# Graph layers with layer norms, ending in adjacency-weighted multi-head attention

A Trainium2 kernel in raw Bass, and a series of changes to it. Each change is traced through the code, then its result is given.

The kernel walks over batch elements of 1024 nodes by 256 features and runs four graph layers, each closed by a layer norm. Most large products are split into high and low float32r parts and formed by TensorE as three matmuls, with ScalarE writing the high part and VectorE the remainder. In the last layer 64 units (8 query tiles by 8 heads) pass through scores, masking on VectorE, exponentials on ScalarE, transposes, and a context product summed in PSUM. The attention buffers `pt_0`, `pt_1`, `c_f` to `rbc` and `xr` share one 32 KiB range per partition with `xt_hi`, `xt_lo`, `u_hi` and `u_lo`. Every engine has its own program, and counting semaphores, most of them with per-element offsets, order the engines and the DMA transfers.

## The inputs

The reference program's inputs, by name, type and shape:

~~~text
x: float32 [8, 1024, 256]
adj: float32 [8, 1024, 1024]
L0_gnn_W: float32 [256, 512]
L1_gnn_Wv: float32 [256, 256]
L1_gnn_bv: float32 [256]
L1_gnn_aw: float32 [512, 1]
L1_gnn_ab: float32 [1]
L1_gnn_Wk: float32 [3, 256, 256]
L1_gnn_bk: float32 [3, 256]
L2_gnn_W1: float32 [256, 256]
L2_gnn_b1: float32 [256]
L2_gnn_W2: float32 [256, 256]
L2_gnn_b2: float32 [256]
L2_gnn_W3: float32 [256, 256]
L2_gnn_b3: float32 [256]
L3_gnn_Wq: float32 [256, 256]
L3_gnn_bq: float32 [256]
L3_gnn_Wk: float32 [256, 256]
L3_gnn_bk: float32 [256]
L3_gnn_Wv: float32 [256, 256]
L3_gnn_bv: float32 [256]
L3_gnn_Wo: float32 [256, 256]
L3_gnn_bo: float32 [256]
~~~

## The kernel

This version passes the check below. Parts that the changes do not touch are left out, as marked.

~~~python
from contextlib import ExitStack
import concourse.bass as bass
from concourse import mybir
F32 = mybir.dt.float32
F32R = mybir.dt.float32r
ALU = mybir.AluOpType
ACT = mybir.ActivationFunctionType
AX = mybir.AxisListType
P = 128
def build_program(nc: bass.Bass, d: dict, out: bass.AP):
    B, N, F = d["x"].shape
    NT = N // P
    FT = F // P
    HALVES = N // 512
    TPH = NT // HALVES
    H = 8
    HD = F // H
    G = P // HD
    UNITS = NT * H
    EPS_DEG, EPS_ROW, EPS_LN = 1e-6, 1e-12, 1e-5
    SLOPE = 0.2
    LAG = 2
    QSCALE = 2.0 * HD ** -0.5
    STACK = 3 * HD
    COPIES = 2 * G * HALVES
    W_L0X, W_L0G, W_K0, W_K1, W_K2, W_G1, W_G2, W_G3, W_Q, W_K, W_V, W_O = range(12)
    BLOCKS = NT // 2
    PAIRS = NT // 2
# ... lines 29 to 33 left out
    TP_ORDER = TP_L0 + TP_L1 + sum([x_units(layer, half) for layer in (2, 3) for half in range(HALVES)], [])
    tp = {unit: n for n, unit in enumerate(TP_ORDER)}
    TP_UNITS = len(TP_ORDER)
    def banks_of(n, unit):
        if n < len(TP_L0):
            return ((4, 5, 2, 3)[n % 4],)
        if unit[0] == "al":
            return ((6, 7), (4, 5))[unit[1] % 2]
        return (4 + n % 2,)
    BANKS = [banks_of(n, unit) for n, unit in enumerate(TP_ORDER)]
    FREED = [max([m + 1 for m in range(n) if set(BANKS[m]) & set(BANKS[n])], default=0) for n in range(TP_UNITS)]
    QK = [(1, 0, 0), (1, 1, 0), (0, 0, 0), (1, 0, 1), (1, 1, 1), (0, 1, 0), (0, 0, 1), (0, 1, 1)]
    PR_ORDER = ([("g", k) for k in range(PAIRS)] + [("layer 0", t) for t in range(NT)] +
# ... lines 47 to 51 left out
    PR_UNITS = len(PR_ORDER)
# ... lines 53 to 55 left out
    x3_d = nc.dram_tensor("x3_spill", [NT, P, F], F32, kind="Internal").ap()
    t_d = nc.dram_tensor("t_spill", [2, NT, P, N], F32, kind="Internal").ap()
    with ExitStack() as ctx:
        def sb(name, shape, dt=F32, stack=ctx):
            return stack.enter_context(nc.sbuf_tensor(name, shape, dt))
        def sem(name):
            return ctx.enter_context(nc.semaphore(name))
# ... lines 63 to 108 left out
            st_bb = sb("st_bb", [P, 2, FT, P], F32, s)
            st_bk = sb("st_bk", [3, F], F32, s)
            st_row = sb("st_row", [1, 2, F], F32, s)
            st_ab = sb("st_ab", [1, 2], F32, s)
        ctx.enter_context(nc.sbuf_tensor("t_area", [P, 2 * NT * N], F32))
        with ExitStack() as s:
            xt_hi = sb("xt_hi", [P, FT, N], F32R, s)
            xt_lo = sb("xt_lo", [P, FT, N], F32R, s)
            u_hi = sb("u_hi", [P, NT * F], F32R, s)
            u_lo = sb("u_lo", [P, NT * F], F32R, s)
        RSLOTS, P0SLOTS, P1SLOTS = 3, 7, 8
        with ExitStack() as s:
            c_f = sb("c_f", [P, 2, P], F32, s)
            c_hi = sb("c_hi", [P, 2, P], F32R, s)
            c_lo = sb("c_lo", [P, 2, P], F32R, s)
            rbc = sb("rbc", [P, 2, P], F32, s)
            pt_1 = sb("pt_1", [P, P1SLOTS - 2, TPH, P], F32, s)
            pt_0 = sb("pt_0", [P, P0SLOTS, TPH, P], F32, s)
            xr = sb("xr", [P, 2, F], F32, s)
        ctx.enter_context(nc.sbuf_tensor("u_area", [P, 4 * NT * F], F32))
        with ExitStack() as s:
            r = sb("r", [P, RSLOTS, N], F32, s)
            pt_2 = sb("pt_2", [P, 2, TPH, P], F32, s)
        with ExitStack() as s:
            al_area = sb("al_area", [P, 4, N], F32, s)
        with ExitStack() as s:
            sj_row = sb("sj_row", [P, N], F32, s)
            ev = sb("ev", [P, 2, N], F32, s)
        with ExitStack() as s:
            qk0_hi = sb("qk0_hi", [P, 2, N], F32R, s)
            qk0_lo = sb("qk0_lo", [P, 2, N], F32R, s)
        with ExitStack() as s:
            y = sb("y", [P, 4, F], F32, s)
        ctx.enter_context(nc.sbuf_tensor("r_area", [P, 4 * N], F32))
        ps = ctx.enter_context(nc.psum_tensor("ps", [P, 8, 512], F32))
        ACC, TP, PR = 0, 4, 6
        uh = u_hi[:, :].rearrange("p (t f) -> p t f", f=F)
        ul = u_lo[:, :].rearrange("p (t f) -> p t f", f=F)
        f32 = lambda ap: ap.bitcast(F32)
        al = lambda t: al_area[:, 1 + t % 3, :]
        def p_half(u, half):
            if half == 0:
                return pt_0[:, u % P0SLOTS, :, :]
            k = (u + P1SLOTS - 2) % P1SLOTS
            return pt_1[:, k, :, :] if k < P1SLOTS - 2 else pt_2[:, k - (P1SLOTS - 2), :, :]
        set_in = sem("set_in")
        set_const = sem("set_const")
        set_pe = sem("set_pe")
        set_act = sem("set_act")
        set_dve = sem("set_dve")
        adj_in = [sem(f"adj_in{t}") for t in range(NT)]
        x_in = [sem(f"x_in{h}") for h in range(2)]
        passed = sem("passed")
        drained = sem("drained")
        t_out = sem("t_out")
        t_in = [sem(f"t_in{k}") for k in range(BLOCKS)]
# ... lines 165 to 221 left out
        def tp_bank(n):
            return ps[:, BANKS[n][0], :]
        def nth(b, per, n):
            return b * per + n
        def qk_place(part, staged, kept):
            ft, m, half = part
            return (staged[:, m * N + half * 512:m * N + (half + 1) * 512] if ft == 1 else
                    kept[:, m, half * 512:(half + 1) * 512])
        def copies_place(n):
            h, m, half = n // 4, n // 2 % 2, n % 2
            return (q_stack, k_stack)[m][0:STACK, h, half * 512:(half + 1) * 512]
        def tp_x(layer, half):
            return tp["x", layer, half, 0]
        def tp_a(layer, j):
            return tp["adj", j, 0]
        def al_pair(t):
            first = BANKS[tp["al", t]][0]
            return ps[:, first:first + 2, :].rearrange("p h (j i) -> p (h j) i", i=P)
        AF_L0, AF_P2, AF_C1, AF_C2, AF_C3, AF_PER = 0, NT, 2 * NT, 2 * NT + 4, 2 * NT + 8, 3 * NT + 8
        U_G, U_V, U_Z, U_C, U_PER = 0, 4, 4 + PAIRS, 4 + 2 * PAIRS, 4 + 5 * PAIRS
        LN_PER = 4 * NT
        block = ctx.enter_context(nc.Block())
        @block.sync
        def _(sp):
# ... lines 246 to 264 left out
            for h in range(2):
                sp.dma_start(xn[:, TPH * h:TPH * (h + 1), :], x_d[0, :, TPH * h:TPH * (h + 1), :]).then_inc(x_in[h], 16)
            for t in range(NT):
                sp.dma_start(adjn[:, t, :], adj_d[0, t]).then_inc(adj_in[t], 16)
            def element(b, last):
# ... lines 270 to 274 left out
                for k in range(BLOCKS):
                    at = slice(2 * k * P, 2 * (k + 1) * P)
                    sp.wait_ge(acc_full, nth(b, AF_PER, AF_P2 + 2 * k + 2))
                    for n, kept in enumerate((t_hi, t_lo)):
                        sp.dma_start(f32(kept[:, :, at]), t_d[n, :, :, at].rearrange("j p n -> p j n")).then_inc(t_in[k], 16)
                for t in range(NT):
                    sp.wait_ge(ln_done, nth(b, LN_PER, 2 * NT + t + 1))
                    sp.dma_start(x3_d[t], xn[:, t, :]).then_inc(spilled, 16)
                for g in range(G):
                    rows = slice(HD * g, HD * (g + 1))
                    for n in range(2):
                        if g == 0:
                            sp.wait_ge(pr_free, nth(b, PR_UNITS, pr["qk", (1, n, 1)] + 1))
                        at = slice(n * N, (n + 1) * N)
                        hi, lo = f32(u_hi[rows, at]), f32(u_lo[rows, at])
                        stack = q_stack if n == 0 else k_stack
                        for part, src in enumerate((hi, hi, lo) if n == 0 else (lo, hi, hi)):
                            sp.dma_start(f32(stack[HD * part:HD * (part + 1), G + g, :]), src).then_inc(stacked[g], 16)
                for g in range(G):
                    sp.wait_ge(stacked[g], nth(b, 16 * 6, 16 * 6))
                for t in range(NT):
                    if t == 0:
                        sp.wait_ge(spilled, nth(b, 16 * NT, 16 * NT))
                    if t >= 2:
                        store(b, t - 2)
                        sp.wait_ge(out_done[t % 2], nth(b, 8 * NT, 16 * (t // 2)))
                    sp.dma_start(xr[:, t % 2, :], x3_d[t]).then_inc(xr_in[t % 2], 16)
                    if not last:
                        sp.wait_ge(masked, nth(b, UNITS, H * (t + 1)))
                        sp.dma_start(adjn[:, t, :], adj_d[b + 1, t]).then_inc(adj_in[t], 16)
                if not last:
                    sp.wait_ge(ctx_done, nth(b, 2 * NT, 2 * NT))
                    for h in range(2):
                        sp.dma_start(xn[:, TPH * h:TPH * (h + 1), :],
                                     x_d[b + 1, :, TPH * h:TPH * (h + 1), :]).then_inc(x_in[h], 16)
                store(b, NT - 2)
                store(b, NT - 1)
# ... lines 312 to 314 left out
            def store(b, t):
                sp.wait_ge(ln_done, nth(b, LN_PER, 3 * NT + t + 1))
                sp.dma_start(out_d[b, t], xr[:, t % 2, :]).then_inc(out_done[t % 2], 16)
            sp.sem_inc(xr_free, 1)
            for b in range(B):
                element(b, b == B - 1)
        SET_LOADS = 16 * (1 + 1 + 3 + 5 + 2 + 2 + 4 + 4)
        @block.gpsimd
        def _(pool):
# ... lines 324 to 331 left out
            def layer_norm(b, layer):
                for t in range(NT):
                    norm_tile(b, layer, t)
# ... lines 335 to 345 left out
            for b in range(B):
# ... lines 347 to 349 left out
                for u in range(UNITS + 13):
# ... lines 351 to 356 left out
                    if u >= 14 and (u - 14) % H == 0 and (u - 14) // H < NT:
                        qt = (u - 14) // H
                        pool.wait_ge(xr_in[qt % 2], nth(b, 8 * NT, 16 * (qt // 2 + 1)))
                        pool.tensor_tensor(xr[:, qt % 2, :], xr[:, qt % 2, :], bias_o[:, :], ALU.add).then_inc(xr_biased, 1)
                    if u < UNITS:
                        pool.wait_ge(masked, nth(b, UNITS, u + 1))
                        if u >= 4:
                            pool.wait_ge(exp_done, nth(b, UNITS, u - 3))
                        pool.tensor_tensor(nmax[:, u % 4:u % 4 + 1], zero[:, :], mmax[:, u % 4:u % 4 + 1],
                                           ALU.subtract).then_inc(neg_max, 1)
        @block.tensor
        def _(pe):
            def three(dst, a_hi, a_lo, b_hi, b_lo, first, last, check=False):
                pe.matmul(dst, a_hi, b_hi, start=first, stop=False, skip_group_check=check)
                pe.matmul(dst, a_hi, b_lo, start=False, stop=False, skip_group_check=check)
                return pe.matmul(dst, a_lo, b_hi, start=False, stop=last, skip_group_check=check)
# ... lines 373 to 403 left out
            def tp_wait(b, n):
                if FREED[n]:
                    pe.wait_ge(tp_free, nth(b, TP_UNITS, FREED[n]))
# ... lines 407 to 430 left out
            def transpose_alpha(b, t):
                pe.wait_ge(al_ready, nth(b, NT, t + 1))
                if t == 0:
                    pe.wait_ge(pr_free, nth(b, PR_UNITS, pr["si", 1] + 1))
                tp_wait(b, tp["al", t])
                for j in range(NT):
                    last = pe.transpose(al_pair(t)[:, j, :], al(t)[:, j * P:(j + 1) * P], ident)
                last.then_inc(tp_full, 1)
            def project(dst, w, rows, a_hi=xt_hi, a_lo=xt_lo):
                for ft in range(FT):
                    last = three(dst, a_hi[:, ft, rows * P:(rows + 1) * P], a_lo[:, ft, rows * P:(rows + 1) * P],
                                 w_hi[:, w, ft, :], w_lo[:, w, ft, :], ft == 0, ft == FT - 1)
                return last
            def pr_bank(b, n):
                if n >= 2 and PR_ORDER[n - 2][0] == "z":
                    pe.wait_ge(pr_act, nth(b, NT + PAIRS, NT + PR_ORDER[n - 2][1] + 1))
                elif n >= 2 and PR_ORDER[n - 2][0] == "layer 0":
                    pe.wait_ge(pr_act, nth(b, NT + PAIRS, PR_ORDER[n - 2][1] + 1))
                elif n >= 2:
                    pe.wait_ge(pr_free, nth(b, PR_UNITS, n - 1))
                return ps[:, PR + n % 2, :]
            def project_pairs(b, name, w, rows_ready, pairs=range(PAIRS)):
                for k in pairs:
                    pe.wait_ge(*rows_ready(k))
                    dst = pr_bank(b, pr[name, k])
                    for s in range(2):
                        last = project(dst[:, s * F:(s + 1) * F], w, 2 * k + s)
                    last.then_inc(pr_full, 1)
            def rows_wait(b, name, j):
                if j % 2 == 0:
                    if name == "z":
                        pe.wait_ge(u_ready, nth(b, PAIRS, j // 2 + 1))
                    else:
                        pe.wait_ge(pr_free, nth(b, PR_UNITS, pr[name, j // 2] + 1))
            def transposed_product(dst, ft, j, half, first, last):
                return three(dst, uh[:, j, ft * P:(ft + 1) * P], ul[:, j, ft * P:(ft + 1) * P],
                             t_hi[:, j, half * 512:(half + 1) * 512], t_lo[:, j, half * 512:(half + 1) * 512],
                             first, last)
            def repeated(w, ft):
                return w[:, ft, 0:1].broadcast_to([P, P])
            def si_columns(b, half):
                dst = pr_bank(b, pr["si", half])
                for t in range(TPH):
                    rows = slice((TPH * half + t) * P, (TPH * half + t + 1) * P)
                    for ft in range(FT):
                        for part in (xt_hi, xt_lo):
                            last = pe.matmul(dst[:, 2 * t:2 * t + 2], part[:, ft, rows], wsi_pair[:, ft, :],
                                             start=(ft == 0 and part is xt_hi), stop=(ft == FT - 1 and part is xt_lo))
                last.then_inc(pr_full, 1)
            def xt_wait(b, layer):
                return lambda k: (tp_free, nth(b, TP_UNITS, tp_x(layer, k // (PAIRS // 2)) + 2))
            def row_product(b, t, af):
# ... lines 483 to 493 left out
            def stack_copies(b, n):
                h, m, half = n // 4, n // 2 % 2, n % 2
                if n >= 4:
                    pe.wait_ge(copies_dve if n % 2 else copies_act, nth(b, COPIES // 2, n // 2 - 1))
                at = slice(half * 512, (half + 1) * 512)
                block = lambda k, count: placer[:, (4 * h + k) * HD:(4 * h + k + count) * HD]
                dst = ps[0:STACK, ACC + n % 4, :]
                if m == 0:
                    pe.matmul(dst, block(2, 3), qk0_hi[:, 0, at], start=True, stop=False)
                    last = pe.matmul(dst, block(0, 3), qk0_lo[:, 0, at], start=False, stop=True)
                else:
                    pe.matmul(dst, block(1, 3), qk0_hi[:, 1, at], start=True, stop=False)
                    last = pe.matmul(dst, block(3, 3), qk0_lo[:, 1, at], start=False, stop=True)
                last.then_inc(copies_full, 1)
            def scores(b, u):
                qt, h = divmod(u, H)
                if u == 0:
                    pe.wait_ge(copies_act, nth(b, COPIES // 2, COPIES // 2))
                    pe.wait_ge(copies_dve, nth(b, COPIES // 2, COPIES // 2))
                if G <= u < 2 * G:
                    pe.wait_ge(stacked[u - G], nth(b, 16 * 6, 16 * 6))
                if u >= 2:
                    pe.wait_ge(masked, nth(b, UNITS, u - 1))
                for half in range(HALVES):
                    last = pe.matmul(ps[:, 2 * (u % 2) + half, :], q_stack[0:STACK, h, qt * P:(qt + 1) * P],
                                     k_stack[0:STACK, h, half * 512:(half + 1) * 512], start=True, stop=True)
                last.then_inc(s_full, 1)
            def transpose_p(b, u):
                pe.wait_ge(exp_done, nth(b, UNITS, u + 1))
                for half in range(HALVES):
                    if u >= 1:
                        pe.wait_ge(p_dve if half == 0 else p_act, nth(b, UNITS, u))
                    for t in range(TPH):
                        last = pe.transpose(ps[:, TP + half, t * P:(t + 1) * P],
                                            r[:, u % RSLOTS, (TPH * half + t) * P:(TPH * half + t + 1) * P], ident)
                    last.then_inc(p_full, 1)
            def context(b, grp, part):
                qt, g = divmod(grp, 2)
                if part == 0:
                    pe.wait_ge(p_dve, nth(b, UNITS, G * grp + G))
                    if grp == 0:
                        pe.wait_ge(pr_free, nth(b, PR_UNITS, PR_UNITS))
                    elif g == 0:
                        pe.wait_ge(c_raw, nth(b, NT, qt))
                else:
                    pe.wait_ge(p_act, nth(b, UNITS, G * grp + G))
                for kt in range(TPH * part, TPH * (part + 1)):
                    for hh in range(G):
                        h = g * G + hh
                        last = pe.matmul(ps[HD * hh:HD * (hh + 1), 6, g * P:(g + 1) * P],
                                         xn[:, kt, h * HD:(h + 1) * HD], p_half(grp * G + hh, kt // TPH)[:, kt % TPH, :],
                                         start=(kt == 0), stop=(kt == NT - 1), tile_position=(0, HD * hh))
                last.then_inc(ctx_done if part else ctx_half, 1)
            def spread_denominators(b, qt):
                pe.wait_ge(rp_ready, nth(b, NT, qt + 1))
                if qt >= 1:
                    pe.wait_ge(h_sum, nth(b, NT, qt))
                for g in range(2):
                    for hh in range(G):
                        h = g * G + hh
                        last = pe.matmul(ps[HD * hh:HD * (hh + 1), 7, g * P:(g + 1) * P],
                                         rprow[:, qt % 2, h:h + 1].broadcast_to([P, HD]), ident[:, :],
                                         start=True, stop=True, tile_position=(0, HD * hh))
                last.then_inc(rbc_full, 1)
            def output(b, qt):
                pe.wait_ge(c_ready, nth(b, NT, qt + 1))
                for g in range(2):
                    last = three(ps[:, 7, 0:F], c_hi[:, g, :], c_lo[:, g, :], w_hi[:, W_O, g, :], w_lo[:, W_O, g, :],
                                 g == 0, g == 1)
                last.then_inc(o_full, 1)
            pe.wait_ge(set_act, 12)
            for b in range(B):
# ... lines 566 to 570 left out
                pe.wait_ge(drained, b + 1)
                project_pairs(b, "g", W_L0G, xt_wait(b, 0), range(2))
                transpose_x_half(b, 0, 1)
                transpose_adj(b, 0, 4)
                transpose_adj(b, 0, 5)
                project_pairs(b, "g", W_L0G, xt_wait(b, 0), range(2, PAIRS))
                transpose_adj(b, 0, 6)
                transpose_adj(b, 0, 7)
                self_part = lambda t: project(pr_bank(b, pr["layer 0", t])[:, 0:F], W_L0X, t).then_inc(pr_full, 1)
                self_part(0)
                self_part(1)
# ... lines 582 to 587 left out
                for half in range(HALVES):
# ... lines 589 to 597 left out
                    if half == 0:
                        si_columns(b, 0)
                        project_pairs(b, "v", W_K2, xt_wait(b, 1), range(2))
                project_pairs(b, "v", W_K2, xt_wait(b, 1), range(2, PAIRS))
                si_columns(b, 1)
                transpose_alpha(b, 0)
                for t in range(NT):
                    if t + 1 < NT:
                        transpose_alpha(b, t + 1)
                    else:
                        project_pairs(b, "z", W_K1, xt_wait(b, 1), range(2))
                    pe.wait_ge(tp_free, nth(b, TP_UNITS, tp["al", t] + 1))
                    dst = ps[:, ACC + t // 2, (t % 2) * F:(t % 2 + 1) * F]
# ... lines 611 to 615 left out
                last.then_inc(hop_full, 1)
                project_pairs(b, "z", W_K1, xt_wait(b, 1), range(2, PAIRS))
                for t in range(NT):
                    project(pr_bank(b, pr["h", t])[:, 0:F], W_K0, t).then_inc(pr_full, 1)
                    row_product(b, t, AF_P2)
                    if t == NT - 3:
                        transpose_x_half(b, 2, 0)
                project_pairs(b, "conv 0", W_G1, xt_wait(b, 2), range(2))
                transpose_x_half(b, 2, 1)
                project_pairs(b, "conv 0", W_G1, xt_wait(b, 2), range(2, PAIRS))
                pe.wait_ge(acc_free, nth(b, 3 * NT, 2 * NT))
                for half in range(HALVES):
                    for k in range(BLOCKS // 2 * half, BLOCKS // 2 * (half + 1)):
                        pe.wait_ge(t_in[k], nth(b, 32, 32))
                    for ft in range(FT):
# ... lines 631 to 634 left out
                        last.then_inc(acc_full, 1)
                h_wait = lambda c: (lambda k: (h_ready, nth(b, 8, 4 * c + (2 if k < NT // 4 else 4))))
                project_pairs(b, "conv 1", W_G2, h_wait(0))
                for half in range(HALVES):
                    for ft in range(FT):
# ... lines 640 to 643 left out
                        last.then_inc(acc_full, 1)
                project_pairs(b, "conv 2", W_G3, h_wait(1))
                for t in range(NT):
                    row_product(b, t, AF_C3)
                    if t == NT - 3:
                        transpose_x_half(b, 3, 0)
                for n, (ft, m, half) in enumerate(QK):
                    if n == 3:
                        transpose_x_half(b, 3, 1)
                    pe.wait_ge(tp_free, nth(b, TP_UNITS, tp_x(3, half) + 2))
                    dst = pr_bank(b, pr["qk", (ft, m, half)])
                    cols_h, w = slice(half * 512, (half + 1) * 512), (W_Q, W_K)[m]
                    for et in range(FT):
                        last = three(dst, w_hi[:, w, et, ft * P:(ft + 1) * P], w_lo[:, w, et, ft * P:(ft + 1) * P],
                                     xt_hi[:, et, cols_h], xt_lo[:, et, cols_h], et == 0, et == FT - 1)
                    last.then_inc(pr_full, 1)
                pe.wait_ge(pr_free, nth(b, PR_UNITS, pr["qk", QK[-1]] + 1))
                for n in range(COPIES):
                    stack_copies(b, n)
                scores(b, 0)
                for s in range(UNITS + 10):
                    if s + 1 < UNITS:
                        scores(b, s + 1)
                    if s < PAIRS:
                        project_pairs(b, "values", W_V, xt_wait(b, 3), range(s, s + 1))
                    if LAG <= s < UNITS + LAG:
                        transpose_p(b, s - LAG)
                    for part in range(2):
                        grp, late = divmod(s - 7 - 2 * part, G)
                        if late == 0 and 0 <= grp < 2 * NT:
                            context(b, grp, part)
                    if s >= 12 and (s - 12) % H == 0 and (s - 12) // H < NT:
                        spread_denominators(b, (s - 12) // H)
                    if s >= 16 and (s - 16) % H == 0 and (s - 16) // H < NT:
                        output(b, (s - 16) // H)
        @block.scalar
        def _(act):
            copy = lambda dst, src, scale=1.0: nc.scalar.activation(dst, src, ACT.Copy, scale=scale)
            act.wait_ge(set_in, SET_LOADS)
            act.wait_ge(set_const, 6)
            for n, slot in enumerate((W_L0X, W_L0G, W_Q, W_K, W_V, W_O)):
                act.wait_ge(set_pe, n + 1)
                copy(w_hi[:, slot, :, :].rearrange("p k o -> p (k o)"), ps[:, TP + n % 2, :],
                     QSCALE if slot == W_Q else 1.0).then_inc(set_act, 1)
            copy(w_hi[:, W_K0:W_G3 + 1, :, :].rearrange("p w k o -> p (w k o)"),
                 st_nat[:, :, :, :].rearrange("p w k o -> p (w k o)")).then_inc(set_act, 1)
# ... lines 690 to 712 left out
            def x_transposed(b, layer, half):
                for ft in range(FT):
                    n = tp_x(layer, half) + ft
                    act.wait_ge(tp_full, nth(b, TP_UNITS, n + 1))
                    copy(xt_hi[:, ft, half * 512:(half + 1) * 512], tp_bank(n)).then_inc(tp_hi, 1)
            def adj_transposed(b, layer, j):
                for half in range(HALVES):
                    n = tp_a(layer, j) + half
                    act.wait_ge(tp_full, nth(b, TP_UNITS, n + 1))
                    copy(t_hi[:, j, half * 512:(half + 1) * 512], tp_bank(n)).then_inc(tp_hi, 1)
            def rows_from_pr(b, name, pairs=range(PAIRS)):
                for k in pairs:
                    n = pr[name, k]
                    act.wait_ge(pr_full, nth(b, PR_UNITS, n + 1))
                    copy(u_hi[:, k * 512:(k + 1) * 512], ps[:, PR + n % 2, :]).then_inc(u_act, 1)
            def hidden(b, c, af):
# ... lines 729 to 737 left out
            def normalise(b, layer, t):
                act.wait_ge(shift_ready, nth(b, LN_PER, layer * NT + t + 1))
                src, dst = (y[:, t % 4, :], xn[:, t, :]) if layer < 3 else (xr[:, t % 2, :], xr[:, t % 2, :])
                act.activation(dst, src, ACT.Identity, bias=shift[:, t % 4:t % 4 + 1],
                               scale=rstd[:, t % 4:t % 4 + 1]).then_inc(ln_done, 1)
            for b in range(B):
# ... lines 744 to 755 left out
                for t in range(NT):
                    n = pr["layer 0", t]
                    act.wait_ge(pr_full, nth(b, PR_UNITS, n + 1))
                    if t >= 2:
                        act.wait_ge(acc_free, nth(b, 3 * NT, t - 1))
# ... lines 761 to 771 left out
                def scaled(t):
                    if t == TPH:
                        act.wait_ge(si_ready, nth(b, 2, 2))
                    act.activation(al(t), sj_row[:, :], ACT.Identity, bias=si_scaled[:, t:t + 1],
                                   scale=SLOPE).then_inc(e_scaled, 1)
                def exponential(t):
                    act.wait_ge(e_lin, nth(b, NT, t + 1))
                    act.activation(al(t), al(t), ACT.Exp).then_inc(e_exp, 1)
# ... lines 780 to 794 left out
                for k in range(NT // 2 + 1):
                    if k < NT // 2:
                        n = pr["z", k]
                        act.wait_ge(pr_full, nth(b, PR_UNITS, n + 1))
                        if k >= 2:
                            act.wait_ge(pr_free, nth(b, PR_UNITS, pr["z", k - 2] + 1))
                        copy(ev[:, k % 2, 0:512], ps[:, PR + n % 2, :]).then_inc(pr_act, 1)
                    if k >= 1:
                        act.wait_ge(pr_free, nth(b, PR_UNITS, pr["z", k - 1] + 1))
                        copy(u_hi[:, (k - 1) * 512:k * 512], ev[:, (k - 1) % 2, 512:1024]).then_inc(u_act, 1)
                for t in range(NT - 3):
# ... lines 806 to 823 left out
                for k, part in enumerate(QK):
# ... lines 825 to 829 left out
                    n = pr["qk", part]
                    act.wait_ge(pr_full, nth(b, PR_UNITS, n + 1))
                    act.activation(qk_place(part, u_hi, qk0_hi), ps[:, PR + n % 2, :], ACT.Identity,
                                   bias=cols[:, 2 + m, ft:ft + 1]).then_inc(qk_hi, 1)
# ... lines 834 to 836 left out
                for s in range(UNITS + 14):
                    if s >= 21 and (s - 21) % H == 0 and (s - 21) // H < NT:
                        normalise(b, 3, (s - 21) // H)
                    if LAG <= s < UNITS + LAG:
                        u = s - LAG
                        if u == 0:
                            for g in range(G):
                                act.wait_ge(stacked[g], nth(b, 16 * 6, 16 * 6))
                        act.wait_ge(p_full, nth(b, 2 * UNITS, 2 * u + 2))
                        if u >= P1SLOTS:
                            act.wait_ge(ctx_done, nth(b, 2 * NT, (u - P1SLOTS) // G + 1))
                        copy(p_half(u, 1).rearrange("p t q -> p (t q)"), ps[:, TP + 1, :]).then_inc(p_act, 1)
                    if s < UNITS:
                        qt, h = divmod(s, H)
                        act.wait_ge(neg_max, nth(b, UNITS, s + 1))
                        if h == 0 and qt >= 2:
                            act.wait_ge(rp_ready, nth(b, NT, qt - 1))
                        act.activation(r[:, s % RSLOTS, :], r[:, s % RSLOTS, :], ACT.Exp, bias=nmax[:, s % 4:s % 4 + 1],
                                       accum_out=prow[:, qt % 2, h:h + 1]).then_inc(exp_done, 1)
                    if s >= 13 and (s - 13) % H == 0 and (s - 13) // H < NT:
                        qt = (s - 13) // H
                        act.wait_ge(rbc_full, nth(b, NT, qt + 1))
                        if qt >= 1:
                            act.wait_ge(c_raw, nth(b, NT, qt))
                        copy(rbc[:, :, :].rearrange("p g q -> p (g q)"), ps[:, 7, 0:2 * P]).then_inc(rbc_ready, 1)
                    if s >= 14 and (s - 14) % H == 0 and (s - 14) // H < NT:
                        qt = (s - 14) // H
                        act.wait_ge(c_raw, nth(b, NT, qt + 1))
                        if qt >= 1:
                            act.wait_ge(o_full, nth(b, NT, qt))
                        copy(c_hi[:, :, :], c_f[:, :, :]).then_inc(c_hi_ready, 1)
        @block.vector
        def _(dve):
# ... lines 870 to 892 left out
            def alone():
                dve.sem_inc(passed, 1)
            def rest(dst, value, hi, done):
                dve.tensor_tensor(dst, value, f32(hi), ALU.subtract).then_inc(done, 1)
            def x_transposed(b, layer, half):
                for ft in range(FT):
                    n = tp_x(layer, half) + ft
                    at = slice(half * 512, (half + 1) * 512)
                    dve.wait_ge(tp_hi, nth(b, TP_UNITS, n + 1))
                    dve.tensor_tensor(xt_lo[:, ft, at], tp_bank(n), f32(xt_hi[:, ft, at]),
                                      ALU.subtract).then_inc(tp_free, 1)
            def adj_transposed(b, layer, j):
                for half in range(HALVES):
                    n = tp_a(layer, j) + half
                    at = slice(half * 512, (half + 1) * 512)
                    dve.wait_ge(tp_hi, nth(b, TP_UNITS, n + 1))
                    dve.tensor_tensor(t_lo[:, j, at], tp_bank(n), f32(t_hi[:, j, at]),
                                      ALU.subtract).then_inc(tp_free, 1)
            def rows_from_pr(b, name, u0, pairs=range(PAIRS)):
                for k in pairs:
                    n = pr[name, k]
                    at = slice(k * 512, (k + 1) * 512)
                    dve.wait_ge(u_act, nth(b, U_PER, u0 + k + 1))
                    dve.tensor_tensor(u_lo[:, at], ps[:, PR + n % 2, :], f32(u_hi[:, at]),
                                      ALU.subtract).then_inc(pr_free, 1)
            def tile_stats(b, layer, t):
                raw_stats(b, layer, t)
                mean_variance(b, layer, t)
            def raw_stats(b, layer, t):
                src = y[:, t % 4, :] if layer < 3 else xr[:, t % 2, :]
                if layer < 3:
                    dve.wait_ge(y_ready, nth(b, 3 * NT, layer * NT + t + 1))
                else:
                    dve.wait_ge(h_sum, nth(b, NT, t + 1))
                dve.bn_stats(stats[:, t % 4, :], src).then_inc(bn_raw, 1)
            def mean_variance(b, layer, t):
                dve.wait_ge(bn_raw, nth(b, LN_PER, layer * NT + t + 1))
                alone()
                dve.bn_aggr(mv[:, t % 4, :], stats[:, t % 4, :]).then_inc(stat_ready, 1)
            def y_free(b, layer, t):
                if t >= 4:
                    dve.wait_ge(ln_done, nth(b, LN_PER, layer * NT + t - 3))
            def relu_residual(b, layer, t):
                y_free(b, layer, t)
                dve.scalar_tensor_tensor(out=y[:, t % 4, :], in0=ev[:, t % 2, F:2 * F], scalar=0.0, in1=xn[:, t, :],
                                         op0=ALU.max, op1=ALU.add).then_inc(y_ready, 1)
            def si_half(b, half):
                n, rows = pr["si", half], slice(TPH * half, TPH * (half + 1))
                dve.wait_ge(pr_full, nth(b, PR_UNITS, n + 1))
                dve.tensor_reduce(si_col[:, rows], ps[:, PR + n % 2, 0:2 * TPH].rearrange("p (t k) -> p t k", k=2),
                                  AX.X, ALU.add).then_inc(pr_free, 1)
                dve.wait_ge(pr_free, nth(b, PR_UNITS, n + 1))
                dve.tensor_scalar(si_scaled[:, rows], si_col[:, rows], SLOPE, None, ALU.mult).then_inc(si_ready, 1)
            def hidden(b, c):
                for k in range(2 * FT):
                    n, half, ft = 4 * c + k, k // FT, k % FT
                    at = slice(half * 512, (half + 1) * 512)
                    dve.wait_ge(h_hi, nth(b, 8, n + 1))
                    rest(xt_lo[:, ft, at], ev[:, n % 2, 0:512], xt_hi[:, ft, at], h_ready)
            for b in range(B):
# ... lines 953 to 995 left out
                def linear(t):
                    dve.wait_ge(e_scaled, nth(b, NT, t + 1))
                    dve.scalar_tensor_tensor(out=al(t), in0=sj_row[:, :], scalar=si_col[:, t:t + 1], in1=al(t),
                                             op0=ALU.add, op1=ALU.max).then_inc(e_lin, 1)
                def weights(t):
                    dve.wait_ge(e_exp, nth(b, NT, t + 1))
                    alone()
                    dve.tensor_tensor_reduce(out=al(t), in0=al(t), in1=adjn[:, t, :], scale=1.0, scalar=0.0, op0=ALU.mult,
                                             op1=ALU.add, accum_out=rsum[:, t:t + 1]).then_inc(al_ready, 1)
# ... lines 1005 to 1025 left out
                for k in range(NT // 2 + 1):
                    if k < NT // 2:
                        dve.wait_ge(pr_act, nth(b, NT + NT // 2, NT + k + 1))
                        if k >= 2:
                            dve.wait_ge(u_ready, nth(b, PAIRS, k - 1))
                        for s in range(2):
                            t = 2 * k + s
                            last = dve.scalar_tensor_tensor(
                                out=ev[:, k % 2, 512 + s * F:512 + (s + 1) * F],
                                in0=ps[:, ACC + k, s * F:(s + 1) * F], scalar=rdeg[:, t:t + 1],
                                in1=ev[:, k % 2, s * F:(s + 1) * F], op0=ALU.mult, op1=ALU.add)
                        last.then_inc(pr_free, 1)
                    if k >= 1:
                        at = slice((k - 1) * 512, k * 512)
                        dve.wait_ge(u_act, nth(b, U_PER, U_Z + k))
                        rest(u_lo[:, at], ev[:, (k - 1) % 2, 512:1024], u_hi[:, at], u_ready)
                for t in range(NT + 1):
                    if t < NT:
                        n = pr["h", t]
                        dve.wait_ge(pr_full, nth(b, PR_UNITS, n + 1))
                        dve.tensor_tensor(ev[:, t % 2, 0:F], ps[:, PR + n % 2, 0:F], bias_k[:, :],
                                          ALU.add).then_inc(pr_free, 1)
                        dve.wait_ge(pr_free, nth(b, PR_UNITS, n + 1))
                        dve.wait_ge(acc_full, nth(b, AF_PER, AF_P2 + t + 1))
                        dve.scalar_tensor_tensor(out=ev[:, t % 2, F:2 * F], in0=ps[:, ACC + t % 4, 0:F],
# ... lines 1051 to 1064 left out
                for t in range(NT + 1):
                    if t < NT:
# ... lines 1067 to 1070 left out
                        y_free(b, 2, t)
                        dve.tensor_tensor(y[:, t % 4, :], ev[:, t % 2, 0:F], xn[:, t, :], ALU.add).then_inc(y_ready, 1)
                        tile_stats(b, 2, t)
                    if t == NT - 3:
                        x_transposed(b, 3, 0)
                for k, part in enumerate(QK):
# ... lines 1077 to 1081 left out
                    dve.scalar_tensor_tensor(out=qk_place(part, u_lo, qk0_lo), in0=ps[:, PR + n % 2, :],
                                             scalar=cols[:, 2 + m, ft:ft + 1], in1=f32(qk_place(part, u_hi, qk0_hi)),
                                             op0=ALU.add, op1=ALU.subtract).then_inc(pr_free, 1)
                for n in range(1, COPIES, 2):
                    dve.wait_ge(copies_full, nth(b, COPIES, n + 1))
                    dve.tensor_copy(copies_place(n), ps[0:STACK, ACC + n % 4, :]).then_inc(copies_dve, 1)
                for s in range(UNITS + 13):
                    if s < UNITS:
                        qt, h = divmod(s, H)
                        dve.wait_ge(s_full, nth(b, UNITS, s + 1))
                        if s >= RSLOTS:
                            dve.wait_ge(p_full, nth(b, 2 * UNITS, 2 * (s - RSLOTS) + 2))
                        if s >= 4:
                            dve.wait_ge(neg_max, nth(b, UNITS, s - 3))
                        alone()
                        dve.tensor_tensor_reduce(
                            out=r[:, s % RSLOTS, :], in0=ps[:, 2 * (s % 2):2 * (s % 2) + 2, :].rearrange("p a c -> p (a c)"),
                            in1=adjn[:, qt, :], scale=1.0, scalar=-3.0e38, op0=ALU.mult, op1=ALU.max,
                            accum_out=mmax[:, s % 4:s % 4 + 1]).then_inc(masked, 1)
                    if s < PAIRS:
                        n = pr["values", s]
                        if s == 0:
                            dve.wait_ge(spilled, nth(b, 16 * NT, 16 * NT))
                        dve.wait_ge(pr_full, nth(b, PR_UNITS, n + 1))
                        dve.tensor_copy(xn[:, 2 * s:2 * s + 2, :].rearrange("p t f -> p (t f)"),
                                        ps[:, PR + n % 2, :]).then_inc(pr_free, 1)
                    if LAG <= s < UNITS + LAG:
                        u = s - LAG
                        if u == 0:
                            for g in range(G):
                                dve.wait_ge(stacked[g], nth(b, 16 * 6, 16 * 6))
                        dve.wait_ge(p_full, nth(b, 2 * UNITS, 2 * u + 1))
                        if u >= P0SLOTS:
                            dve.wait_ge(ctx_half, nth(b, 2 * NT, (u - P0SLOTS) // G + 1))
                        dve.tensor_copy(p_half(u, 0).rearrange("p t q -> p (t q)"), ps[:, TP, :]).then_inc(p_dve, 1)
                    if s >= 8 and (s - 8) % H == 0 and (s - 8) // H < NT:
                        qt = (s - 8) // H
                        dve.wait_ge(exp_done, nth(b, UNITS, H * (qt + 1)))
                        if qt >= 2:
                            dve.wait_ge(rbc_full, nth(b, NT, qt - 1))
                        dve.reciprocal(rprow[:, qt % 2, :], prow[:, qt % 2, :]).then_inc(rp_ready, 1)
                    if s >= 14 and (s - 14) % H == 0 and (s - 14) // H < NT:
                        qt = (s - 14) // H
                        dve.wait_ge(rbc_ready, nth(b, NT, qt + 1))
                        dve.wait_ge(ctx_done, nth(b, 2 * NT, 2 * qt + 2))
                        dve.tensor_tensor(c_f[:, :, :].rearrange("p g q -> p (g q)"), ps[:, 6, 0:2 * P],
                                          rbc[:, :, :].rearrange("p g q -> p (g q)"), ALU.mult).then_inc(c_raw, 1)
                    if s == H * (NT - 1) + 15:
                        dve.wait_ge(c_hi_ready, nth(b, NT, NT))
# ... lines 1131 to 1142 left out
def kernel(**inputs):
# ... lines 1144 to 1149 left out
    for name, value in inputs.items():
        a = np.ascontiguousarray(value)
        arrays[f"in_{name}"] = a
        drams[name] = nc.dram_tensor(f"in_{name}", a.shape, mybir.dt.from_np(a.dtype), kind="ExternalInput").ap()
    shape = arrays["in_x"].shape
    out = nc.dram_tensor("out", shape, F32, kind="ExternalOutput").ap()
# ... lines 1156 to 1159 left out
~~~

## The check

Each version is built for the chip and then run in the instruction-level simulator with its race detector on. The run must end, and the outputs must be finite and agree with the reference within bounds. A version can fail by a data race (a PSUM bank conflict among them), a semaphore race, a deadlock, NaN or inf, wrong values, a read of memory that it has not written, or a refusal by the build. The simulator fills memory that was never written with NaN and refuses most reads of bytes that still belong to an earlier tile.

## Change 1, to the kernel above

~~~diff
--- before.py
+++ after.py
@@ -118,12 +118,12 @@
             u_lo = sb("u_lo", [P, NT * F], F32R, s)
         RSLOTS, P0SLOTS, P1SLOTS = 3, 7, 8
         with ExitStack() as s:
+            pt_0 = sb("pt_0", [P, P0SLOTS, TPH, P], F32, s)
+            pt_1 = sb("pt_1", [P, P1SLOTS - 2, TPH, P], F32, s)
             c_f = sb("c_f", [P, 2, P], F32, s)
             c_hi = sb("c_hi", [P, 2, P], F32R, s)
             c_lo = sb("c_lo", [P, 2, P], F32R, s)
             rbc = sb("rbc", [P, 2, P], F32, s)
-            pt_1 = sb("pt_1", [P, P1SLOTS - 2, TPH, P], F32, s)
-            pt_0 = sb("pt_0", [P, P0SLOTS, TPH, P], F32, s)
             xr = sb("xr", [P, 2, F], F32, s)
         ctx.enter_context(nc.sbuf_tensor("u_area", [P, 4 * NT * F], F32))
         with ExitStack() as s:
@@ -149,7 +149,7 @@
         def p_half(u, half):
             if half == 0:
                 return pt_0[:, u % P0SLOTS, :, :]
-            k = (u + P1SLOTS - 2) % P1SLOTS
+            k = u % P1SLOTS
             return pt_1[:, k, :, :] if k < P1SLOTS - 2 else pt_2[:, k - (P1SLOTS - 2), :, :]
         set_in = sem("set_in")
         set_const = sem("set_const")
@@ -527,23 +527,26 @@
                         last = pe.transpose(ps[:, TP + half, t * P:(t + 1) * P],
                                             r[:, u % RSLOTS, (TPH * half + t) * P:(TPH * half + t + 1) * P], ident)
                     last.then_inc(p_full, 1)
-            def context(b, grp, part):
+            def context(b, grp, kts):
                 qt, g = divmod(grp, 2)
-                if part == 0:
-                    pe.wait_ge(p_dve, nth(b, UNITS, G * grp + G))
-                    if grp == 0:
-                        pe.wait_ge(pr_free, nth(b, PR_UNITS, PR_UNITS))
-                    elif g == 0:
-                        pe.wait_ge(c_raw, nth(b, NT, qt))
-                else:
-                    pe.wait_ge(p_act, nth(b, UNITS, G * grp + G))
-                for kt in range(TPH * part, TPH * (part + 1)):
+                for kt in kts:
+                    if kt == 0:
+                        pe.wait_ge(p_dve, nth(b, UNITS, G * grp + G))
+                        if grp == 0:
+                            pe.wait_ge(pr_free, nth(b, PR_UNITS, PR_UNITS))
+                        elif g == 0:
+                            pe.wait_ge(c_raw, nth(b, NT, qt))
+                    if kt == TPH:
+                        pe.wait_ge(p_act, nth(b, UNITS, G * grp + G))
                     for hh in range(G):
                         h = g * G + hh
                         last = pe.matmul(ps[HD * hh:HD * (hh + 1), 6, g * P:(g + 1) * P],
                                          xn[:, kt, h * HD:(h + 1) * HD], p_half(grp * G + hh, kt // TPH)[:, kt % TPH, :],
                                          start=(kt == 0), stop=(kt == NT - 1), tile_position=(0, HD * hh))
-                last.then_inc(ctx_done if part else ctx_half, 1)
+                    if kt == TPH - 1:
+                        last.then_inc(ctx_half, 1)
+                    if kt == NT - 1:
+                        last.then_inc(ctx_done, 1)
             def spread_denominators(b, qt):
                 pe.wait_ge(rp_ready, nth(b, NT, qt + 1))
                 if qt >= 1:
@@ -661,19 +664,21 @@
                 for n in range(COPIES):
                     stack_copies(b, n)
                 scores(b, 0)
+                PIECES = {7: (0, range(0, 3)), 8: (0, range(3, 6)), 9: (0, range(6, 8)),
+                          10: (1, range(0, 2)), 11: (1, range(2, 4)), 12: (1, range(4, 6)), 13: (1, range(6, 8))}
                 for s in range(UNITS + 10):
-                    if s + 1 < UNITS:
+                    if s + 1 < UNITS and s < LAG:
                         scores(b, s + 1)
-                    if s < PAIRS:
-                        project_pairs(b, "values", W_V, xt_wait(b, 3), range(s, s + 1))
+                        project_pairs(b, "values", W_V, xt_wait(b, 3), range(2 * s, 2 * s + 2))
                     if LAG <= s < UNITS + LAG:
                         transpose_p(b, s - LAG)
-                    for part in range(2):
-                        grp, late = divmod(s - 7 - 2 * part, G)
-                        if late == 0 and 0 <= grp < 2 * NT:
-                            context(b, grp, part)
-                    if s >= 12 and (s - 12) % H == 0 and (s - 12) // H < NT:
-                        spread_denominators(b, (s - 12) // H)
+                    if s + 1 < UNITS and s >= LAG:
+                        scores(b, s + 1)
+                    for at, (g, kts) in PIECES.items():
+                        if s >= at and (s - at) % H == 0 and (s - at) // H < NT:
+                            context(b, 2 * ((s - at) // H) + g, kts)
+                    if s >= 11 and (s - 11) % H == 0 and (s - 11) // H < NT:
+                        spread_denominators(b, (s - 11) // H)
                     if s >= 16 and (s - 16) % H == 0 and (s - 16) // H < NT:
                         output(b, (s - 16) // H)
         @block.scalar
@@ -1098,12 +1103,12 @@
                             out=r[:, s % RSLOTS, :], in0=ps[:, 2 * (s % 2):2 * (s % 2) + 2, :].rearrange("p a c -> p (a c)"),
                             in1=adjn[:, qt, :], scale=1.0, scalar=-3.0e38, op0=ALU.mult, op1=ALU.max,
                             accum_out=mmax[:, s % 4:s % 4 + 1]).then_inc(masked, 1)
-                    if s < PAIRS:
-                        n = pr["values", s]
-                        if s == 0:
+                    for k in range(2 * s, 2 * s + 2) if s < LAG else ():
+                        n = pr["values", k]
+                        if k == 0:
                             dve.wait_ge(spilled, nth(b, 16 * NT, 16 * NT))
                         dve.wait_ge(pr_full, nth(b, PR_UNITS, n + 1))
-                        dve.tensor_copy(xn[:, 2 * s:2 * s + 2, :].rearrange("p t f -> p (t f)"),
+                        dve.tensor_copy(xn[:, 2 * k:2 * k + 2, :].rearrange("p t f -> p (t f)"),
                                         ps[:, PR + n % 2, :]).then_inc(pr_free, 1)
                     if LAG <= s < UNITS + LAG:
                         u = s - LAG
~~~

The change swaps the placement of the `pt_0`, `pt_1` and `c_f`-to-`rbc` buffers, renumbers the `p_half` slots, issues the values projections two pairs per step, and splits `context` into smaller pieces among reordered PE steps. Two things are to be checked: whether every values read of `xt_hi` and `xt_lo` finishes before `p_half` writes cover them, and whether the new PE order leaves every semaphore wait reachable.

Per partition, `xt_hi` covers 0–8 KiB of the shared range and `xt_lo` 8–16 KiB. `pt_0` now takes 0–14 KiB, and `pt_1` slot 0, unit 0's slot by `k = u % P1SLOTS`, takes 14–16 KiB. TensorE issues values pairs 0 and 1 at s = 0, pairs 2 and 3 at s = 1, and unit 0's `transpose_p` at s = 2. VectorE copies unit 0 after `p_full` 1, ScalarE after 2. The Trainium skill (TensorE: Matmul & The Clock Gate) has matmuls complete in program order, so either count covers every values read.

Pairs 2 and 3 need `pr_free` from pairs 0 and 1, which VectorE copies at its step 0. From s = 2, `transpose_p` needs unit s - 3 copied and `scores` needs mask s - 1, both from step s - 1 elsewhere. VectorE's step s needs scores from s - 1 and transposes from s. `ctx_half` rises at 8 and 11 for copies at 9 and 13, `ctx_done` at 9 and 13 for copies at 10 and 14. `rp_ready` for step 11 comes from step 8. Each of these waits points backwards, so no circle closes among them. For qt >= 1 the spread also waits for `h_sum`, which follows the `output` issued three steps earlier and whose increment is among the lines left out.

Verdict: it passes the check.

Result: the version passed the check.

## Change 2, on top of change 1

~~~diff
--- before.py
+++ after.py
@@ -858,8 +858,8 @@
                             act.wait_ge(rp_ready, nth(b, NT, qt - 1))
                         act.activation(r[:, s % RSLOTS, :], r[:, s % RSLOTS, :], ACT.Exp, bias=nmax[:, s % 4:s % 4 + 1],
                                        accum_out=prow[:, qt % 2, h:h + 1]).then_inc(exp_done, 1)
-                    if s >= 13 and (s - 13) % H == 0 and (s - 13) // H < NT:
-                        qt = (s - 13) // H
+                    if s >= 12 and (s - 12) % H == 0 and (s - 12) // H < NT:
+                        qt = (s - 12) // H
                         act.wait_ge(rbc_full, nth(b, NT, qt + 1))
                         if qt >= 1:
                             act.wait_ge(c_raw, nth(b, NT, qt))
@@ -1103,12 +1103,12 @@
                             out=r[:, s % RSLOTS, :], in0=ps[:, 2 * (s % 2):2 * (s % 2) + 2, :].rearrange("p a c -> p (a c)"),
                             in1=adjn[:, qt, :], scale=1.0, scalar=-3.0e38, op0=ALU.mult, op1=ALU.max,
                             accum_out=mmax[:, s % 4:s % 4 + 1]).then_inc(masked, 1)
-                    for k in range(2 * s, 2 * s + 2) if s < LAG else ():
-                        n = pr["values", k]
-                        if k == 0:
+                    if s < PAIRS:
+                        n = pr["values", s]
+                        if s == 0:
                             dve.wait_ge(spilled, nth(b, 16 * NT, 16 * NT))
                         dve.wait_ge(pr_full, nth(b, PR_UNITS, n + 1))
-                        dve.tensor_copy(xn[:, 2 * k:2 * k + 2, :].rearrange("p t f -> p (t f)"),
+                        dve.tensor_copy(xn[:, 2 * s:2 * s + 2, :].rearrange("p t f -> p (t f)"),
                                         ps[:, PR + n % 2, :]).then_inc(pr_free, 1)
                     if LAG <= s < UNITS + LAG:
                         u = s - LAG
~~~

The change moves ScalarE's copy into `rbc` one step earlier and has VectorE drain one values pair per step over four steps, while TensorE still issues two per step. Two things are to be checked: whether the `pr_free` waits in `pr_bank` are always met without a cycle between TensorE and VectorE, and whether `rbc` is written only after `rbc_full` and the previous `c_raw`.

For values pair k, `pr_bank` waits for `pr_free` of the unit two places before. Pairs 0 and 1 find query and key units there, which TensorE has already waited for. At s = 1, pair 2 needs pair 0, copied at VectorE's step 0, and pair 3 needs pair 1, copied at step 1. That step 1 waits only for `s_full` 2 and pair 1's `pr_full`, both from TensorE's s = 0. Step 2 needs `scores(b, 2)`, issued ahead of pair 2. Step 3 needs `scores(b, 3)` and `p_full` 2, both from TensorE's s = 2, where `scores` needs `masked` 2 from step 1 and the transposes need `exp_done` 1. The four copies end at step 3, and the first `context` asks for them at s = 7.

ScalarE's copy into `rbc` now stands at s = 8qt + 12. It still sits behind `rbc_full` qt + 1, raised by the spread at TensorE's 8qt + 11, and for qt >= 1 behind `c_raw` qt. That count is VectorE's multiply of the previous tile, which reads `rbc` at step 8qt + 6 and needs `ctx_done` 2qt from TensorE's 8qt + 5. Both conditions hold whenever the copy runs, and neither depends on it.

Verdict: it passes the check.

Result: the version passed the check.

## Change 3, to the kernel above

~~~diff
--- before.py
+++ after.py
@@ -122,9 +122,9 @@
             c_hi = sb("c_hi", [P, 2, P], F32R, s)
             c_lo = sb("c_lo", [P, 2, P], F32R, s)
             rbc = sb("rbc", [P, 2, P], F32, s)
+            xr = sb("xr", [P, 2, F], F32, s)
+            pt_0 = sb("pt_0", [P, P0SLOTS, TPH, P], F32, s)
             pt_1 = sb("pt_1", [P, P1SLOTS - 2, TPH, P], F32, s)
-            pt_0 = sb("pt_0", [P, P0SLOTS, TPH, P], F32, s)
-            xr = sb("xr", [P, 2, F], F32, s)
         ctx.enter_context(nc.sbuf_tensor("u_area", [P, 4 * NT * F], F32))
         with ExitStack() as s:
             r = sb("r", [P, RSLOTS, N], F32, s)
@@ -295,6 +295,7 @@
                 for t in range(NT):
                     if t == 0:
                         sp.wait_ge(spilled, nth(b, 16 * NT, 16 * NT))
+                        sp.wait_ge(pr_free, nth(b, PR_UNITS, PR_UNITS))
                     if t >= 2:
                         store(b, t - 2)
                         sp.wait_ge(out_done[t % 2], nth(b, 8 * NT, 16 * (t // 2)))
~~~

The change places `xr` and `pt_0` ahead of `pt_1` in the shared area and makes the sync queue wait for all of `pr_free` before the first `xr` load. Two things are to be checked: whether the `xr` loads start only after the values projections have read the `xt_hi` bytes beneath, and whether each first write of a `pt_0` slot follows the last read of the `xt_hi` or `xt_lo` bytes beneath.

`xr` now lies at 4–6 KiB of the shared range, under `xt_hi[:, 1, 0:512]`. A full `pr_free` count includes VectorE's four values copies, each behind the `pr_full` of that pair's last matmul. The added wait on the sync queue therefore puts the first load behind every values read. That load is safe.

`pt_0` follows at 6–20 KiB, so slot 0 is 6–8 KiB, which is `xt_hi[:, 1, 512:1024]`: row blocks 4 to 7, read by values pairs 2 and 3. `u % P0SLOTS` sends unit 0 there. TensorE issues pair 2 and then unit 0's `transpose_p` at s = 2, but pair 3 only at s = 3. VectorE copies unit 0 at its own s = 2 after `p_full` 1, and it waits for pair 3's `pr_full` only at s = 3. Pair 3's `ft` = 1 matmuls then read row blocks 6 and 7, at 7–8 KiB, from bytes that `pt_0` has taken.

A second fault is that the next element's `x_transposed` rewrites the bytes of `xr` behind `tp_full` alone. It needs a second element, so the read of `xt_hi` comes first.

Verdict: it reads memory that it has not written, or goes out of bounds.

Result: the version read memory that it had not written, or went out of bounds.

~~~text
RuntimeError: Attempt to read data for sbuf tensor xt_hi (id: 54) accessed memory that's potentially conflicting with
  - pt_0 (line 60, 
~~~

## Change 4, to the kernel above

~~~diff
--- before.py
+++ after.py
@@ -122,9 +122,9 @@
             c_hi = sb("c_hi", [P, 2, P], F32R, s)
             c_lo = sb("c_lo", [P, 2, P], F32R, s)
             rbc = sb("rbc", [P, 2, P], F32, s)
+            xr = sb("xr", [P, 2, F], F32, s)
+            pt_0 = sb("pt_0", [P, P0SLOTS, TPH, P], F32, s)
             pt_1 = sb("pt_1", [P, P1SLOTS - 2, TPH, P], F32, s)
-            pt_0 = sb("pt_0", [P, P0SLOTS, TPH, P], F32, s)
-            xr = sb("xr", [P, 2, F], F32, s)
         ctx.enter_context(nc.sbuf_tensor("u_area", [P, 4 * NT * F], F32))
         with ExitStack() as s:
             r = sb("r", [P, RSLOTS, N], F32, s)
@@ -148,8 +148,8 @@
         al = lambda t: al_area[:, 1 + t % 3, :]
         def p_half(u, half):
             if half == 0:
-                return pt_0[:, u % P0SLOTS, :, :]
-            k = (u + P1SLOTS - 2) % P1SLOTS
+                return pt_0[:, (u + P0SLOTS - 2) % P0SLOTS, :, :]
+            k = u % P1SLOTS
             return pt_1[:, k, :, :] if k < P1SLOTS - 2 else pt_2[:, k - (P1SLOTS - 2), :, :]
         set_in = sem("set_in")
         set_const = sem("set_const")
@@ -295,6 +295,7 @@
                 for t in range(NT):
                     if t == 0:
                         sp.wait_ge(spilled, nth(b, 16 * NT, 16 * NT))
+                        sp.wait_ge(pr_free, nth(b, PR_UNITS, PR_UNITS))
                     if t >= 2:
                         store(b, t - 2)
                         sp.wait_ge(out_done[t % 2], nth(b, 8 * NT, 16 * (t // 2)))
~~~

The change moves `xr` and `pt_0` ahead of `pt_1`, rotates the slot numbering of both halves in `p_half`, and adds a `pr_free` wait before the first `xr` load. Two things are to be checked: whether each first `pt_0` write follows the last read of the `xt_hi`, `xt_lo` or `u_hi` bytes beneath, and whether the added `pr_free` wait covers every values read under `xr` and can always be met.

`pt_0` sits at 6–20 KiB. `(u + P0SLOTS - 2) % P0SLOTS` sends units 0 and 1 to slots 5 and 6, under `u_hi`, behind the `stacked` waits. Unit 2 takes slot 0 at 6–8 KiB after `p_full` 5, from TensorE's s = 4, past values pair 3 at s = 3. This place holds.

`xr` is at 4–6 KiB, and a full `pr_free` count covers the values reads there. VectorE reaches it at step 3 without needing an `xr` load. The start of `xr`'s life holds too.

What decides is the end of `xr`'s life. Those 2 KiB are `xt_hi[:, 1, 0:512]`, which ScalarE's `x_transposed` of half 0 rewrites in the next element, waiting only for `tp_full`. The `"g"` pairs just behind `pe.wait_ge(drained, b + 1)` already need this half, so its transposes stand ahead of that wait. The sync queue issues the next `xn` loads before `store(b, NT - 2)`, and its last `out_done[0]` wait ahead of those loads stops at 48, while that store brings 64. The Trainium skill (DMA: Bandwidth & Descriptors) leaves only the completion semaphore to order a transfer. ScalarE overwrites `xr` while the store may still be reading it.

Verdict: it fails with a data race.

Result: the version failed with a data race.

~~~text
RaceCondition: Single-core race (core 0)
WRITE(xt_hi) without proper synchronization with prior op READ(xr) that updates out_done0 to 64, but this WRITE only waited on out_done0 >= 48. The prior op is SDMA packets on HWDGE queue of SP (qSPDynamicHW) engines 0,1,2,3,4,5,6,7,8,9,10,11,12,13,14,15 (#112 on engine 0).
Prior Instruction I-216 :  SP DMACopy wait:S[ln_done]>=31 out=[dt.float32@out_set+196608:[[256, 128], [1, 256]]] in=[dt.float32@xr_set:[[512, 128], [1, 256]]] queue=qSPDynamicHW mode=Copy oob_is_err=True cce_op=AluOpType.bypass single_packet=False ant_dge_precooked=True  update:S[out_done0]+=16
Current Instruction I-33895 : ACT Activation wait:S[tp_full]>=46 out=[dt.float32r@xt_hi_set+1024:[[2048, 128], [1, 512]]] in=[dt.float32@ps_set+2560:[[4096, 128], [1, 512]], 0, 1, 0] func=ActivationFunctionType.Copy  update:S[tp_hi]++1
~~~

## Change 5, to the kernel above

~~~diff
--- before.py
+++ after.py
@@ -122,9 +122,9 @@
             c_hi = sb("c_hi", [P, 2, P], F32R, s)
             c_lo = sb("c_lo", [P, 2, P], F32R, s)
             rbc = sb("rbc", [P, 2, P], F32, s)
+            xr = sb("xr", [P, 2, F], F32, s)
+            pt_0 = sb("pt_0", [P, P0SLOTS, TPH, P], F32, s)
             pt_1 = sb("pt_1", [P, P1SLOTS - 2, TPH, P], F32, s)
-            pt_0 = sb("pt_0", [P, P0SLOTS, TPH, P], F32, s)
-            xr = sb("xr", [P, 2, F], F32, s)
         ctx.enter_context(nc.sbuf_tensor("u_area", [P, 4 * NT * F], F32))
         with ExitStack() as s:
             r = sb("r", [P, RSLOTS, N], F32, s)
@@ -148,8 +148,8 @@
         al = lambda t: al_area[:, 1 + t % 3, :]
         def p_half(u, half):
             if half == 0:
-                return pt_0[:, u % P0SLOTS, :, :]
-            k = (u + P1SLOTS - 2) % P1SLOTS
+                return pt_0[:, (u + P0SLOTS - 2) % P0SLOTS, :, :]
+            k = u % P1SLOTS
             return pt_1[:, k, :, :] if k < P1SLOTS - 2 else pt_2[:, k - (P1SLOTS - 2), :, :]
         set_in = sem("set_in")
         set_const = sem("set_const")
~~~

The change moves `xr` and `pt_0` ahead of `pt_1` in the shared area and rotates the slot numbering of both halves in `p_half`, leaving all waits as they were. Two things are to be checked: whether the first writes of `pt_0` slots follow the last values reads of the bytes beneath, and whether the `xr` loads are ordered after the values projections' reads of `xt_hi` there.

`pt_0` now takes 6–20 KiB and `pt_1` 20–32 KiB. The rotation sends units 0 and 1 to `pt_0` slots 5 and 6, at 16–20 KiB under `u_hi`, behind the `stacked` waits. Unit 2 goes to slot 0 at 6–8 KiB after `p_full` 5, from TensorE's s = 4, and values pair 3 was issued at s = 3. This place holds.

`xr` lies at 4–6 KiB, exactly `xt_hi[:, 1, 0:512]`. Before its first load the sync queue has waited for `pr_free` of the units (1, 0, 1) and (1, 1, 1), the fourth and fifth of `QK`, then for `stacked` and `spilled`. None of these counts covers a later unit. The sixth, (0, 1, 0), has half 0, and at `et` = 1 two of its three matmuls read those same bytes. Values pairs 0 and 1 read them again afterwards. The load can therefore write `xr` while the query and key projection still reads `xt_hi`, and that unit is met ahead of the values pairs.

A second fault, the next element's `x_transposed` writing over `xr` behind `tp_full` alone, needs a second element and so comes later.

Verdict: it fails with a data race.

Result: the version failed with a data race.

~~~text
RaceCondition: Single-core race (core 0)
WRITE(xr) without proper synchronization with prior op READ(xt_hi) which is PE instruction #1658, but this WRITE is only synchronized with PE instructions through #1652. The current op is SDMA packets on HWDGE queue of SP (qSPDynamicHW) engines 0,1,2,3,4,5,6,7,8,9,10,11,12,13,14,15 (#88 on engine 0).
Prior Instruction I-6825 :  PE Matmult out=[dt.float32@ps_set+3584:[[4096, 128], [1, 512]]] in=[dt.float32r@xt_hi_set+1024:[[2048, 128], [1, 512]], dt.float32r@w_lo_set+4864:[[6144, 128], [1, 128]]] start_tensor_calc=False stop_tensor_calc=True tile_size=(128, 128) tile_position=(0, 0)  update:S[pr_full]++1
[cut]
~~~

## Change 6, to the kernel above

~~~diff
--- before.py
+++ after.py
@@ -148,8 +148,8 @@
         al = lambda t: al_area[:, 1 + t % 3, :]
         def p_half(u, half):
             if half == 0:
-                return pt_0[:, u % P0SLOTS, :, :]
-            k = (u + P1SLOTS - 2) % P1SLOTS
+                return pt_0[:, (u + P0SLOTS - 2) % P0SLOTS, :, :]
+            k = u % P1SLOTS
             return pt_1[:, k, :, :] if k < P1SLOTS - 2 else pt_2[:, k - (P1SLOTS - 2), :, :]
         set_in = sem("set_in")
         set_const = sem("set_const")
@@ -295,6 +295,7 @@
                 for t in range(NT):
                     if t == 0:
                         sp.wait_ge(spilled, nth(b, 16 * NT, 16 * NT))
+                        sp.wait_ge(pr_free, nth(b, PR_UNITS, PR_UNITS))
                     if t >= 2:
                         store(b, t - 2)
                         sp.wait_ge(out_done[t % 2], nth(b, 8 * NT, 16 * (t // 2)))
~~~

The change rotates the slot numbering of both halves in `p_half` and adds a `pr_free` wait on the sync queue before the first `xr` load, keeping the buffer placement. Two things are to be checked: whether the first units' writes into `pt_1` follow the values projections' last reads of the `xt_hi` bytes beneath, and whether the added `pr_free` wait can be met without anything the sync queue issues later.

`pt_1` stays at 4–16 KiB, and `k = u % P1SLOTS` now sends unit 0 to slot 0 and unit 1 to slot 1. Slot 0, at 4–6 KiB, is `xt_hi[:, 1, 0:512]`, row blocks 0 to 3, read by values pairs 0 and 1 at TensorE's s = 0 and 1. ScalarE writes it after `p_full` 2, from s = 2. Slot 1, at 6–8 KiB, holds row blocks 4 to 7 of pairs 2 and 3. It is written after `p_full` 4, and at s = 3 pair 3 is issued ahead of `transpose_p`. Matmuls complete in program order (the Trainium skill, TensorE: Matmul & The Clock Gate), so both writes follow the reads. `pt_0` lies wholly under `u_hi` and `u_lo`, behind `stacked`.

The last `pr_free` increment is VectorE's copy of values pair 3 at step 3. Up to there VectorE needs `spilled`, `stacked`, scores and transposes of the first units. The sync queue has already issued the spills and stacks. An `xr` load is first awaited by the pool engine's `xr_in` wait at u = 14. The added wait is met without anything queued behind it.

Verdict: it passes the check.

Result: the version passed the check.
